# A change to a kernel

A Trainium2 kernel in raw Bass. Each change is traced through the code before it is run; then its result is given, and at the end why.

## The inputs

From the reference program:

~~~python
kernel_name = 'mk_seq_preln_d2_jaxref_r8_099da6'
~~~

The reference program's inputs, by name, type and shape:

~~~text
L0_attn_u: float32 [1, 2048, 128]
L0_attn_W_in: float32 [1064, 128]
L0_attn_conv_w: float32 [288, 1, 4]
L0_attn_conv_b: float32 [288]
L0_attn_dt_bias: float32 [8]
L0_attn_A_log: float32 [8]
L0_attn_D_param: float32 [8]
L0_attn_ln_gamma: float32 [256]
L0_attn_ln_beta: float32 [256]
L0_attn_W_gate: float32 [256, 256]
L0_attn_b_gate: float32 [256]
L0_attn_W_out: float32 [128, 512]
L0_ffn_ln1_w: float32 [128]
L0_ffn_ln1_b: float32 [128]
L0_ffn_ln2_w: float32 [128]
L0_ffn_ln2_b: float32 [128]
L0_ffn_Wqkv: float32 [128, 384]
L0_ffn_bqkv: float32 [384]
L0_ffn_Wo: float32 [128, 128]
L0_ffn_bo: float32 [128]
L0_ffn_gate_W: float32 [128, 8]
L0_ffn_fc1_w: float32 [8, 512, 128]
L0_ffn_fc1_b: float32 [8, 512]
L0_ffn_fc2_w: float32 [8, 128, 512]
L0_ffn_fc2_b: float32 [8, 128]
L1_attn_in_proj_w: float32 [128, 512]
L1_attn_in_proj_b: float32 [512]
L1_attn_conv_w: float32 [256, 1, 4]
L1_attn_conv_b: float32 [256]
L1_attn_x_proj_w: float32 [256, 288]
L1_attn_x_proj_b: float32 [288]
L1_attn_dt_proj_w: float32 [16, 256]
L1_attn_dt_proj_b: float32 [256]
L1_attn_D: float32 [256]
L1_attn_out_proj_w: float32 [256, 128]
L1_attn_out_proj_b: float32 [128]
L1_ffn_w1_w: float32 [512, 128]
L1_ffn_w1_s: float32 [512]
L1_ffn_w2_w: float32 [512, 128]
L1_ffn_w2_s: float32 [512]
L1_ffn_h1_w: float32 [512, 512]
L1_ffn_h1_s: float32 [512]
L1_ffn_h2_w: float32 [512, 512]
L1_ffn_h2_s: float32 [512]
L1_ffn_w3_w: float32 [128, 512]
L1_ffn_w3_s: float32 [128]
~~~

## The kernel

This version passes the check below. Parts that the changes do not touch are left out, as marked.

~~~python
from contextlib import ExitStack
import concourse.bass as bass
from concourse import mybir
F32 = mybir.dt.float32
F32R = mybir.dt.float32r
BF16 = mybir.dt.bfloat16
ALU = mybir.AluOpType
ACT = mybir.ActivationFunctionType
AX = mybir.AxisListType
P = 128
T = 2048
D = 128
BLK = 512
NB = T // BLK
TPB = BLK // P
NT = T // P
EPS = 1e-5
NEG = -1e30
H0, HD0, NS0, CONV = 8, 32, 16, 4
DI = 256
HA, HDA = 16, 8
NE, FF = 8, 512
FC = FF // P
# ... lines 24 to 26 left out
B_ROWS, B_SLOTS = 4, 2
A_NEED = 174176
CS_SLOTS = 3
# ... lines 30 to 35 stand in the diff
    ("fc1_b", NE * FC), ("in1_b", 4), ("conv1_w", 2 * CONV), ("conv1_b", 2), ("xu_b", 2), ("xdB_b", 1),
    ("dt1_b", 2), ("d1", 2), ("w1_s", HC), ("w2_s", HC), ("h1_s", HC), ("h2_s", HC), ("w3_s", 1),
    ("out1_b", 1),
# ... lines 39 to 45 left out
class Order:
    def __init__(self, eng, sem):
        self.eng, self.sem, self.n = eng, sem, 0
    def did(self, ins):
        ins.then_inc(self.sem, 1)
        self.n += 1
        return self.n
    def wait(self, n=None):
        self.eng.wait_ge(self.sem, self.n if n is None else n)
class Fillings:
    def __init__(self, banks, names, emptied):
        self.banks, self.names, self.emptied = banks, names, emptied
        self.at = {name: n for n, name in enumerate(names)}
    def bank(self, *name):
        return self.banks[self.at[name] % len(self.banks)]
    def take(self, pe, *name):
        n = self.at[name]
        if n >= len(self.banks):
            pe.wait_ge(*self.emptied(*self.names[n - len(self.banks)]))
        return self.bank(*name)
def build(nc, a):
# ... lines 67 to 73 left out
    def sb(name, shape, dt, at=None):
        size = 4 if dt in (F32, F32R) else 2
        for s in shape[1:]:
            size *= s
        size = (size + 31) // 32 * 32
        if at is None:
            at = free[0]
            free[0] += size
        t = nc.alloc_sbuf_tensor_at(name, shape, dt, offset=at + BASE)
        t_end[name] = at + size
        return t
    t_end = {}
    BASE = (nc.sbuf_base + 31) // 32 * 32
    with ctx:
        x_tok = sb("x_tok", [P, NT, D], F32)
# ... lines 89 to 94 left out
        one = sb("one", [P, 1], F32)
# ... lines 96 to 99 left out
        ln_rs = sb("ln_rs", [P, 2, TPB], F32)
        xn = sb("xn", [P, TPB, D], F32)
        xT = [sb("xT_hi", [D, BLK], F32R), sb("xT_lo", [D, BLK], F32R)]
# ... lines 103 to 111 stand in the diff
        dte = sb("dte", [P, BLK], F32)
        dtA = sb("dtA", [P, BLK], F32)
        cs_bc = sb("cs_bc", [P, CS_SLOTS, H0, P], F32)
# ... lines 115 to 123 left out
        state = sb("state", [P, 2, DI], F32)
        stmp = sb("stmp", [P, DI], F32)
        y_fm_even = sb("y_fm_even", [P, 2, BLK], F32)
        dt, cs, ecs, cdec, bdec = ([sb(f"{n}_even", [P, BLK], F32)] for n in ("dt", "cs", "ecs", "cdec", "bdec"))
        yn = sb("yn", [P, TPB, DI], F32)
        yst = sb("yst", [P, TPB, 6], F32)
        ymv = sb("ymv", [P, TPB, 2], F32)
# ... lines 131 to 136 stand in the diff
        wqkv = [sb("wqkv_hi", [P, 3, P], F32R), sb("wqkv_lo", [P, 3, P], F32R)]
        wo = sb("wo", [P, D], F32)
        bv = sb("bv", [P, D], F32)
        bo = sb("bo", [P, D], F32)
        W_END = free[0]
        xs = [xs_even, sb("xs_odd", [P, 4, BLK], F32)]
# ... lines 143 to 147 left out
        inner = sb("inner", [P, NT, D], F32)
        I_END = free[0]
        kz = sb("kz", [P, HA, T], BF16)
        qa = sb("qa", [P, HA // 2, T], BF16)
        VW = HA * (HDA + 1)
# ... lines 153 to 242 left out
        bank = [psum[:, i, :] for i in range(8)]
        s_pair = [psum[:, 0:2, :], psum[:, 2:4, :]]
        S = {n: sem(n) for n in """
            ln_var ln_rstd ln_turned ln_xn pj_act pj_dve xT_lo yn_done yg_done sg_done end_act x_mixed xT_hi
            pj_filled dec_done tok_dve turned m_done xs_ready e_done e_causal y_done state_done
            s_filled yt_filled yb_filled gate_filled out_filled conv_hist dt_done
            dt_lnd cs_done eb_done conv_done y2_done y_var y_rstd cs_saved nx_ready nx_split
# ... lines 250 to 252 left out
            gT_done gelu_done moe_added nx2_ready lg_filled gates_done gT_filled lgm_done ex8_done ew_split
            gate_in1 hid_filled slot_in2 down_done hid_gated slot_in3 ew_split_hi gate_in2 moe_copied
            moe_turned moe_pool_consts in_moe c_in_read c_u_read c_db_read c_dt_read b_saved c_mixed
# ... lines 256 to 262 stand in the diff
        def ln_stats_dve(o, dve, u, src, double=False, wait=True):
            for i in range(TPB):
                o.did(dve.bn_stats(ln_st[:, i, :], src[:, i, :]))
            o.wait()
            for i in range(TPB):
                o.did(dve.bn_aggr(ln_mv[:, i, :], ln_st[:, i, :]))
            o.wait()
            if double:
                o.did(dve.tensor_scalar(ln_ve[:, 1, :], ln_mv[:, :, 1], 1.0 + EPS, EPS * EPS, ALU.mult, ALU.add))
            dve.tensor_scalar(ln_ve[:, 0, :], ln_mv[:, :, 1], EPS, None, ALU.add).then_inc(S["ln_var"], 1)
            if wait:
                dve.wait_ge(S["ln_rstd"], u + 1)
        def ln_apply_dve(dve, u, src, dst, which):
            if u >= 1:
                dve.wait_ge(S["ln_turned"], u)
            for i in range(TPB):
                ins = dve.tensor_scalar(dst[:, i, :], src[:, i, :], ln_mv[:, i, 0:1], ln_rs[:, which, i:i + 1],
                                        ALU.subtract, ALU.mult)
# ... lines 281 to 296 left out
        def mixer_parts(g):
            b, c = divmod(g, TPB)
            parts = [("end", b - 2, 4), ("front", b, 4)] if c == 0 else [("end", b - 2, 5)] if c == 1 else []
            parts += [("front", b + 1, c), ("end", b - 1, c)]
# ... lines 301 to 314 stand in the diff
        ring = Fillings(bank[0:3] + bank[5:7], [name for n in range(5) for name in mixer_fills("front", 0, n)] +
                        [name for g in range(G_END) for part in mixer_parts(g) for name in mixer_fills(*part)], mixer_emptied)
        def front_pe(pe, b, part):
            if part == 0:
                ln_pe(pe, b, ring.take(pe, "x", b, 0))
            if part in (1, 2):
# ... lines 321 to 329 stand in the diff
            b, c = divmod(g, TPB)
            cc = slice(c * P, (c + 1) * P)
            pe.wait_ge(S["dec_done"], b + 1)
# ... lines 333 to 339 left out
            pe.wait_ge(S["xs_ready"], 4 * b + 4)
            pe.transpose(turn_b[:, 0:P], xs[b % 2][:, 0, cc], ident[:, :])
            pe.transpose(turn_b[:, P:2 * P], xs[b % 2][:, 1, cc], ident[:, :])
            pe.matmul(turn_b[:, 2 * P:3 * P], xs[b % 2][0:NS0, 2, cc], xs[b % 2][0:NS0, 3, cc], start=True, stop=True).then_inc(S["turned"], 1)
# ... lines 344 to 360 left out
        def end_pe(pe, b, part):
# ... lines 362 to 377 left out
            elif part == 3:
                pe.wait_ge(S["yg_done"], 2 * b + 2)
                if b == 0:
                    pe.wait_ge(S["in_wg"], 16)
                for m in range(2):
                    out = ring.take(pe, "gate", b, m)
# ... lines 384 to 386 left out
            elif part == 4:
                pe.wait_ge(S["pj_dve"], 2 * b + 2)
                pe.wait_ge(S["y2_done"], b + 1)
                out = ring.take(pe, "out", b, 0)
                for k in range(4):
                    src = skip[:, b % 3, k, :] if k < 2 else y2[:, k - 2, :]
                    ins = pe.matmul(out[:, :], wg_raw[:, 4 + k, :], src, start=(k == 0), stop=(k == 3))
                ins.then_inc(S["out_filled"], 1)
            elif part == 5:
                out = ring.take(pe, "mix", b, 0)
                pe.wait_ge(S["end_act"], b + 1)
# ... lines 398 to 417 stand in the diff
                act.activation(dtv[:, :], pj(DTREP), ACT.Identity, bias=C("dt_bias")).then_inc(S["pj_act"], 1)
                if b >= 1:
# ... lines 420 to 426 stand in the diff
                    act.wait_ge(S["out_filled"], 2 * (b - 3) + 2)
                o.did(act.activation(dte[:, :], dta[:, :], ACT.Exp, scale=-1.0))
                o.wait()
                act.activation(dta[:, :], dte[:, :], ACT.Ln, bias=one[:, 0:1]).then_inc(S["dt_lnd"], 1)
            elif part == 3:
# ... lines 432 to 435 left out
                    act.wait_ge(S["dec_done"], b)
                act.activation(ecs[b % 2][:, :], cs[b % 2][:, :], ACT.Exp)
                for c in range(TPB):
# ... lines 439 to 447 stand in the diff
            sp.wait_ge(S["cs_done"], b + 1)
            sp.dma_start(cs_rows[b], cs[b % 2][0:P:NS0, :]).then_inc(S["cs_saved"], 16)
        def cs_load_sp(sp, g):
# ... lines 451 to 454 left out
            sp.dma_start(cs_bc[:, g % CS_SLOTS, :, :], cs_rows[b, :, c * P:(c + 1) * P].partition_broadcast(P)
# ... lines 456 to 477 left out
        def end_act(act, b, part):
            if part == 1:
                if b >= 1:
                    act.wait_ge(S["y2_done"], b)
                for half in range(2):
                    act.wait_ge(S["yb_filled"], 2 * b + half + 1)
                    act.activation(yg[:, half, :], ring.bank("yb", b, half)[:, :], ACT.Identity,
                                   scale=C("gamma", half), bias=C("beta", half)).then_inc(S["yg_done"], 1)
            elif part == 3:
                for m in range(2):
                    act.wait_ge(S["gate_filled"], 2 * b + m + 1)
                    act.activation(sg[:, m, :], ring.bank("gate", b, m)[:, :], ACT.Sigmoid,
                                   bias=C("b_gate", m)).then_inc(S["sg_done"], 1)
            elif part == 4:
                act.wait_ge(S["dt_lnd"], min(b + 3, NB))
                act.wait_ge(S["out_filled"], 2 * b + 1)
                act.activation(dte[:, :], ring.bank("out", b, 0)[:, :], ACT.Copy).then_inc(S["end_act"], 1)
        def lo_part(dve, out, value, hi):
            return dve.tensor_tensor(out, value, hi.bitcast(F32), ALU.subtract)
# ... lines 497 to 506 stand in the diff
                    ins = dve.scalar_tensor_tensor(cacc[:, j, :], convin[:, j, k:k + BLK], w, cacc[:, j, :], ALU.mult, ALU.add)
                    if k < CONV - 1:
                        conv0_at[j] = o.did(ins)
                    else:
                        ins.then_inc(S["conv_done"], 1)
        def front_early_dve(o, dve, b, part):
# ... lines 513 to 516 left out
            elif part == 2:
                dve.wait_ge(S["conv_hist"], b + 1)
                if b >= 1:
                    dve.wait_ge(S["xs_ready"], 4 * b)
                conv0_dve(o, dve, b, (0, 1))
            elif part == 3:
                dve.wait_ge(S["dt_lnd"], b + 1)
                o.did(dve.scalar_tensor_tensor(dt[b % 2][:, :], dtv[:, :], 0.0, dta[:, :], ALU.max, ALU.add))
                o.wait()
                dve.tensor_scalar(dtA[:, :], dt[b % 2][:, :], a_neg[:, 0:1], None, ALU.mult).then_inc(S["dt_done"], 1)
# ... lines 527 to 529 left out
                for c in range(TPB):
                    cc = slice(c * P, (c + 1) * P)
                    ins = dve.tensor_tensor_scan(cs[b % 2][:, cc], one[:, 0:1].broadcast_to([P, P]), dtA[:, cc], 0.0,
                                                 ALU.mult, ALU.add)
                ins.then_inc(S["cs_done"], 1)
                conv0_dve(o, dve, b, (2, 3))
        def front_late_dve(o, dve, b, part):
            if part == 0:
                if b == 0:
                    dve.memset(convin[:, :, 0:CONV - 1], 0.0).then_inc(S["conv_hist"], 1)
                else:
                    dve.tensor_copy(convin[:, :, 0:CONV - 1], convin[:, :, BLK:BLK + CONV - 1]).then_inc(S["conv_hist"], 1)
            elif part == 2:
# ... lines 543 to 550 stand in the diff
                ln_pool(pool, b)
            elif part == 3:
                if b >= 2:
                    pool.wait_ge(S["state_done"], TPB * (b - 1) + 1)
                pool.wait_ge(S["xs_ready"], 4 * b + 2)
                pool.wait_ge(S["eb_done"], b + 1)
                o.did(pool.tensor_tensor(bdec[b % 2][:, :], xs[b % 2][:, 2, :], eb[:, :], ALU.mult))
                pool.tensor_tensor(cdec[b % 2][:, :], xs[b % 2][:, 3, :], ecs[b % 2][:, :], ALU.mult).then_inc(S["dec_done"], 1)
        def end_pool(o, pool, b, part):
# ... lines 560 to 562 left out
            elif part == 3:
# ... lines 564 to 566 left out
                pool.tensor_tensor(y2[:, :, :], sg[:, :, :], yg[:, :, :], ALU.mult).then_inc(S["y2_done"], 1)
        def chunk_front_dve(dve, g):
# ... lines 569 to 573 left out
            dve.tensor_scalar(ncs_tok[:, s, :], turn_a[:, P:2 * P:NS0], -1.0, None, ALU.mult).then_inc(S["tok_dve"], 1)
# ... lines 575 to 577 left out
            dve.tensor_tensor(xdt[:, s, :, :], turn_b[:, 0:2 * P].rearrange("p (h d) -> p h d", h=H0),
                              dt_tok[:, s, :].unsqueeze(2).broadcast_to([P, H0, HD0]), ALU.mult).then_inc(S["tok_dve"], 1)
        def chunk_mid_dve(dve, g):
            s = g % 2
            for half in range(2):
                hs = slice(4 * half, 4 * half + 4)
                dve.wait_ge(S["e_causal"], 2 * g + half + 1)
                dve.tensor_tensor(mdec[:, s, hs, :], edec[:, s, hs, :],
                                  turn_b[:, 2 * P:3 * P].unsqueeze(1).broadcast_to([P, 4, P]), ALU.mult).then_inc(S["m_done"], 1)
        def chunk_back_dve(o, dve, g):
# ... lines 588 to 595 left out
            dve.tensor_tensor(stmp[:, :], ys_bank[:, 2 * P:4 * P], headmask[:, :, :].rearrange("p h d -> p (h d)"),
                              ALU.mult).then_inc(S["y_done"], 1)
            dve.wait_ge(S["y_done"], g + 1)
            dve.scalar_tensor_tensor(state[:, (g + 1) % 2, :], state[:, g % 2, :], ecs[b % 2][:, (c + 1) * P - 1:(c + 1) * P],
                                     stmp[:, :], ALU.mult, ALU.add).then_inc(S["state_done"], 1)
        def end_early_dve(o, dve, b, part):
# ... lines 602 to 607 left out
            o.wait()
            for i in range(TPB):
                o.did(dve.bn_aggr(ymv[:, i, :], yst[:, i, :]))
            o.wait()
# ... lines 612 to 663 left out
        def qkv_act(act, b):
# ... lines 665 to 667 left out
            act.activation(nx[:, :], bank[0][:, :], ACT.Identity, scale=C("ln1_w"), bias=C("ln1_b")).then_inc(S["nx_ready"], 1)
            for j, bias in enumerate(("bq", "bk")):
# ... lines 670 to 672 left out
                act.activation(qk_f[:, j, :], bank[1 + j][:, :], ACT.Identity, bias=C(bias)).then_inc(S["qk_evac"], 1)
# ... lines 674 to 773 left out
        def take(pe, *name):
            n = fill_at[name]
            if n >= 3:
                pe.wait_ge(*emptied(fills[n - 3]))
            return ring_m[n % 3]
# ... lines 779 to 805 left out
        def mneg_dve(o, dve, k):
# ... lines 807 to 812 left out
            dve.tensor_scalar(mneg[:, k % 2, :], mneg[:, k % 2, :], -1.0, None, ALU.mult).then_inc(S["mneg_done"], 1)
# ... lines 814 to 857 left out
        def probs_act(act, k, kp, hh):
# ... lines 859 to 865 left out
            act.activation(probs[:, st % 2, hh, :, lo:], s_pair[n % 2][:, :, lo:], ACT.Exp, scale=SCALE).then_inc(S["p_done"], 1)
        def values_pe(pe, k, kp, j):
# ... lines 868 to 875 left out
            for hh in range(4):
                at = kt * VW + (4 * grp + hh) * (HDA + 1)
# ... lines 878 to 1046 left out
        def route_act(act, kind, b):
            if kind == "nx":
# ... lines 1049 to 1052 left out
                act.activation(nx2f[:, :], tail_bank("route_x", b)[:, :], ACT.Identity, scale=C("ln2_w"),
                               bias=C("ln2_b")).then_inc(S["nx2_ready"], 1)
# ... lines 1055 to 1060 left out
        def route_stats_dve(o, dve, b):
            dve.wait_ge(S["att_done"], b + 1)
            ln_stats_dve(o, dve, 2 * NB + b, inner[:, b * TPB:(b + 1) * TPB, :], wait=False)
# ... lines 1064 to 1075 left out
        def route_top2_dve(o, dve, b):
# ... lines 1077 to 1087 left out
            o.wait(n_max - 1)
            o.did(dve.tensor_tensor(equal[:, :, :, :], equal[:, :, :, :], lower8[:, :, :].unsqueeze(1).broadcast_to(shape), ALU.mult))
            o.wait(n_max)
            dve.tensor_tensor(lg[:, :, :], lg[:, :, :], lgm[:, :, :].broadcast_to([P, TPB, NE]), ALU.subtract).then_inc(S["lgm_done"], 1)
            o.wait()
            o.did(dve.tensor_tensor(above[:, :, :, :], above[:, :, :, :], equal[:, :, :, :], ALU.add))
            o.wait()
            o.did(dve.tensor_reduce(rank[:, :, :], above[:, :, :, :], AX.X, ALU.add))
            o.wait()
        def route_gates_dve(o, dve, b):
            dve.wait_ge(S["ex8_done"], b + 1)
            o.did(dve.scalar_tensor_tensor(rank[:, :, :], rank[:, :, :], 1.5, ex8[:, :, :], ALU.is_lt, ALU.mult))
            o.wait()
            o.did(dve.tensor_reduce(lgm[:, :, 0], rank[:, :, :], AX.X, ALU.add))
            o.wait()
            o.did(dve.reciprocal(lgm[:, :, 0], lgm[:, :, 0]))
            o.wait()
            if b >= 1:
                dve.wait_ge(S["gT_filled"], b)
            dve.tensor_tensor(gates[:, :, :], rank[:, :, :], lgm[:, :, :].broadcast_to([P, TPB, NE]),
                              ALU.mult).then_inc(S["gates_done"], 1)
# ... lines 1109 to 1130 left out
        def experts_act(act, n):
# ... lines 1132 to 1134 left out
            for m in range(FC):
                act.wait_ge(S["hid_filled"], FC * n + m + 1)
                act.activation(hid[:, n % HID_SLOTS, m, :], moe_fill.bank("hid", n, m)[:, :], ACT.Gelu,
                               bias=C("fc1_b", FC * e + m)).then_inc(S["gelu_done"], 1)
        def experts_dve(dve, n):
            dve.wait_ge(gate_in[n % G_SLOTS], 16 * (n // G_SLOTS + 1))
            for half in range(2):
                dve.wait_ge(S["gelu_done"], FC * n + FC // 2 * (half + 1))
                part = hid[:, n % HID_SLOTS, FC // 2 * half:FC // 2 * (half + 1), :]
                dve.tensor_tensor(part, part, gate_bc[n % G_SLOTS][:, :].unsqueeze(1).broadcast_to([P, FC // 2, BLK]),
                                  ALU.mult).then_inc(S["hid_gated"], 1)
        def split_weights_act(act, e):
            act.wait_ge(slot_in[e % EW_SLOTS], 16 * (e // EW_SLOTS + 1))
            act.activation(ew_hi[e % EW_SLOTS][:, :, :], ew_raw[e % EW_SLOTS][:, 0:FC, :], ACT.Copy).then_inc(S["ew_split_hi"], 1)
# ... lines 1149 to 1167 left out
        def moe_sp(sp):
# ... lines 1169 to 1178 left out
            for n in range(3, N_UNITS):
# ... lines 1180 to 1184 left out
                if n == 5:
                    sp.dma_start(sw[:, :, :], a["scan"].rearrange("p (j m) -> p j m", m=P)).then_inc(S["in_sw"], 16)
                    sp.dma_start(out1_b[:, :], a["out1_b"].partition_broadcast(P)).then_inc(S["in_sw"], 16)
# ... lines 1188 to 1193 left out
        def experts_copy_act(act, b):
# ... lines 1195 to 1197 left out
            act.activation(moe_sb[:, b % 2, :], bank[b][:, :], ACT.Copy).then_inc(S["moe_copied"], 1)
# ... lines 1199 to 1272 left out
        def moe_pool(o, pool):
            pool.wait_ge(S["s_scores"], 4 * step_base[14])
            o.did(pool.memset(lower8[:, :, :], 1.0))
            o.wait()
# ... lines 1277 to 1333 left out
        def scan_take(pe, kind, b, j):
            first = b == 0 and kind != "out"
            if first:
                pe.wait_ge(S["moe_copied"], scan_fill0.at[kind, b, j] % 2 + 1)
            return (scan_fill0 if first else scan_fill1).take(pe, kind, b, j)
        def scan_front_pe(pe, b, part):
            if part == "turn":
                ln_pe(pe, LN_C + b, scan_take(pe, "x", b, 0))
            elif part in ("x", "z"):
                if b == 0:
                    pe.wait_ge(S["in_sw"], 32)
                pe.wait_ge(S["xT_hi"], NB + b + 1)
# ... lines 1346 to 1365 left out
        def scan_front_act(o, act, b, part):
            if part == "apply":
# ... lines 1368 to 1370 left out
                for i in range(TPB):
                    ins = act.activation(xn[:, i, :], x_tok[:, b * TPB + i, :], ACT.Identity, scale=ln_rs[:, 0, i:i + 1],
                                         bias=ln_nb[:, i:i + 1])
                ins.then_inc(S["ln_xn"], 1)
            elif part == "hi":
                act.wait_ge(S["ln_turned"], LN_C + b + 1)
                if b >= 1:
                    act.wait_ge(S["c_in_filled"], 4 * b)
# ... lines 1379 to 1385 stand in the diff
                    act.wait_ge(S["c_in_filled"], 4 * b + j + 1)
                    act.activation(cin1[:, j, CONV - 1:], scan_bank("in", b, j)[:, :], ACT.Identity,
                                   bias=C("in1_b", j)).then_inc(S["c_in_read"], 1)
            elif part == "tap":
                for j in range(2):
# ... lines 1391 to 1394 left out
                    act.activation(scan_bank("cv", b, j)[:, :], cin1[:, j, 0:BLK], ACT.Identity,
                                   scale=C("conv1_w", CONV * j)).then_inc(S["c_tap"], 1)
            elif part == "z":
                if b >= 2:
                    act.wait_ge(S["y1_ready"], b - 1)
                for j in range(2):
                    act.wait_ge(S["c_in_filled"], 4 * b + j + 3)
                    act.activation(sz1[b % 2][:, j, :], scan_bank("in", b, 2 + j)[:, :], ACT.Silu,
# ... lines 1403 to 1409 stand in the diff
            elif part == "u":
                if b >= 2:
                    act.wait_ge(S["c_out_filled"], b - 1)
                for m in range(2):
                    act.wait_ge(S["c_u_filled"], 2 * b + m + 1)
                    act.activation(u1[:, b % 2, m, :], scan_bank("u", b, m)[:, :], ACT.Identity,
                                   bias=C("xu_b", m)).then_inc(S["c_u_read"], 1)
            elif part == "db":
# ... lines 1418 to 1421 left out
                act.activation(dB[:, :], scan_bank("db", b, 0)[:, :], ACT.Identity,
                               bias=C("xdB_b")).then_inc(S["c_db_read"], 1)
            elif part == "dt":
                for m in range(2):
                    act.wait_ge(S["c_dt_filled"], 2 * b + m + 1)
                    act.activation(dv1[:, m, :], scan_bank("dt", b, m)[:, :], ACT.Identity,
                                   bias=C("dt1_b", m)).then_inc(S["c_dt_read"], 1)
            else:
                act.wait_ge(S["c_dt_read"], 2 * b + 2)
                o.did(act.activation(da1[:, :, :], dv1[:, :, :], ACT.Abs))
                o.wait()
                o.did(act.activation(da1[:, :, :], da1[:, :, :], ACT.Exp, scale=-1.0))
                o.wait()
                act.activation(da1[:, :, :], da1[:, :, :], ACT.Ln, bias=one[:, 0:1]).then_inc(S["dt_lnd"], 1)
        conv1_at = {}
        def scan_front_dve(o, dve, b, part):
            if part == "stats":
# ... lines 1439 to 1441 left out
                o.wait()
                for i in range(TPB):
                    o.did(dve.bn_aggr(ln_mv[:, i, :], ln_st[:, i, :]))
                o.wait()
                if b == 0:
                    dve.memset(cin1[:, :, 0:CONV - 1], 0.0).then_inc(S["conv_hist"], 1)
                o.did(dve.tensor_scalar(ln_ve[:, 1, :], ln_mv[:, :, 0], -1.0, None, ALU.mult))
                o.wait()
                dve.tensor_scalar(ln_ve[:, 0, :], ln_mv[:, :, 1], EPS, None, ALU.add).then_inc(S["ln_var"], 1)
            elif part in ("conv0", "conv1"):
                for k in (1, 2) if part == "conv0" else (3,):
                    for j in range(2):
# ... lines 1454 to 1456 left out
                        else:
                            o.wait(conv1_at[j])
# ... lines 1459 to 1461 left out
                        else:
                            ins.then_inc(S["conv_done"], 1)
# ... lines 1464 to 1469 left out
            else:
                o.wait()
                for m in range(2):
                    dve.wait_ge(S["c_u_read"], 2 * b + m + 1)
                    dve.scalar_tensor_tensor(du[:, b % 2, m, :], scan_bank("u", b, m)[:, :], C("xu_b", m), delta[:, b % 2, m, :],
                                             ALU.add, ALU.mult).then_inc(S["delta_ready"], 1)
# ... lines 1476 to 1482 left out
        def state_act(act, b, n):
# ... lines 1484 to 1488 left out
            act.activation(decay[k % 2], delta[:, b % 2, :, :], ACT.Exp, scale=-float(n + 1)).then_inc(S["decay_done"], 1)
# ... lines 1490 to 1492 left out
        def b_load_sp(sp, at):
            b, g = divmod(at, NS1 // B_ROWS)
            sp.wait_ge(S["b_saved"], 16 * (NB + b + 1))
            if at >= B_SLOTS:
                sp.wait_ge(S["drive_done"], B_ROWS * (at - B_SLOTS + 1))
            sp.dma_start(b_bc[:, at % B_SLOTS, :, :], b_rows[b, B_ROWS * g:B_ROWS * (g + 1), :].partition_broadcast(P)
                         ).then_inc(slot_in[at % B_SLOTS], 16)
# ... lines 1500 to 1513 left out
        def state_pool(pool, b, n):
            k = NS1 * b + n
            if n % B_ROWS == 0:
                at = k // B_ROWS
                pool.wait_ge(slot_in[at % B_SLOTS], B_FROM + 16 * (at // B_SLOTS + 1))
# ... lines 1519 to 1523 left out
            pool.tensor_tensor(drive[:, k % 2, :, :], du[:, b % 2, :, :], rows.unsqueeze(1).broadcast_to([P, 2, BLK]),
                               ALU.mult).then_inc(S["drive_done"], 1)
        def scan_front_pool(o, pool, b, part):
            pool.wait_ge(S["ln_var"], LN_C + b + 1)
            o.did(pool.tensor_tensor(ln_rs[:, 0, :], ln_ve[:, 0, :], mhalf[:, 0:TPB], ALU.pow))
            o.wait()
            pool.tensor_tensor(ln_nb[:, :], ln_ve[:, 1, :], ln_rs[:, 0, :], ALU.mult).then_inc(S["ln_rstd"], 1)
# ... lines 1531 to 1542 left out
        def state_last_act(act, b, n):
            k = NS1 * b + n
            act.wait_ge(S["scanned"], k + 1)
            act.activation(hlast[:, n, :], hst[:, k % HBUF, :, BLK - 1], ACT.Copy).then_inc(S["hlast_done"], 1)
        def scan_y_dve(o, dve, b):
# ... lines 1548 to 1551 left out
            for j in range(2):
                o.wait(n - 1 + j)
# ... lines 1554 to 1613 left out
        def scan_bias_pool(pool, b):
            pool.wait_ge(S["c_mixed"], b + 1)
            xb = x_tok[:, b * TPB:(b + 1) * TPB, :]
            pool.tensor_tensor(xb, xb, out1_b[:, :].unsqueeze(1).broadcast_to([P, TPB, D]), ALU.add).then_inc(S["x1_done"], 1)
# ... lines 1618 to 1654 left out
        def net_pe(pe):
# ... lines 1656 to 1658 left out
            for b in range(NB):
                pe.wait_ge(S["xT_lo"], b + 1)
                for m in range(HC):
                    for name, w0 in (("w1", W_1), ("w2", W_2)):
                        mm3(pe, net_fill.take(pe, name, b, m)[:, :], fweights(w0 + m), [x[:, :] for x in xT]).then_inc(S["f_filled"], 1)
# ... lines 1664 to 1683 left out
        def net_hi_act(act, b):
            act.wait_ge(S["ln_turned"], LN_D + b + 1)
            act.activation(xT[0][:, :], net_fill.bank("x", b, 0)[:, :], ACT.Copy).then_inc(S["xT_hi"], 1)
        def net_act(act):
            act.wait_ge(S["c_mixed"], NB)
            net_hi_act(act, 0)
            for b in range(NB):
                for m in range(HC):
# ... lines 1692 to 1694 left out
                    act.activation(fa[:, m % 2, :], net_fill.bank("w1", b, m)[:, :], ACT.Silu,
                                   scale=C("w1_s", m)).then_inc(S["f_a_done"], 1)
                for m in range(HC):
                    act.wait_ge(S["f_prod"], HC * b + m + 1)
                    act.activation(fhs[0][:, 0, m, :], fh[:, m, :], ACT.Copy).then_inc(S["f_hi"], 1)
                for l, scale in enumerate(("h1_s", "h2_s")):
                    for m in range(HC):
# ... lines 1702 to 1705 left out
                        act.activation(fhs[0][:, l + 1, m, :], src, ACT.Gelu, scale=C(scale, m)).then_inc(S["f_g_hi"], 1)
# ... lines 1707 to 1711 left out
                act.activation(fo[:, b % 2, :], net_fill.bank("w3", b, 0)[:, :], ACT.Identity, scale=C("w3_s")).then_inc(S["f_o_done"], 1)
# ... lines 1713 to 1717 left out
        def net_lo_dve(dve, b):
            dve.wait_ge(S["xT_hi"], 2 * NB + b + 1)
# ... lines 1720 to 1725 left out
        def net_dve(o, dve):
            net_lo_dve(dve, 0)
            for b in range(NB):
                for m in range(HC):
# ... lines 1730 to 1733 left out
                    dve.scalar_tensor_tensor(fh[:, m, :], net_fill.bank("w2", b, m)[:, :], C("w2_s", m), fa[:, m % 2, :],
                                             ALU.mult, ALU.mult).then_inc(S["f_prod"], 1)
# ... lines 1736 to 1756 left out
        def fweights_act(act, c):
            act.wait_ge(fw_in[c % 2], 16 * (c // 2 + 1))
            act.activation(fw[0][:, 4 * c:4 * c + 4, :], fw_raw[:, c % 2, :, :], ACT.Copy).then_inc(S["fw_hi"], 1)
# ... lines 1760 to 1762 left out
        block = ctx.enter_context(nc.Block())
        @block.sync
        def _(sp):
# ... lines 1766 to 1771 stand in the diff
            sp.dma_start(bv[:, :], a["bv"].partition_broadcast(P)).then_inc(S["in_wo"], 16)
            sp.dma_start(bo[:, :], a["bo"].partition_broadcast(P)).then_inc(S["in_wo"], 16)
            mixer_sp(sp)
# ... lines 1775 to 1782 left out
            for b in range(NB):
                sp.wait_ge(S["f_added"], b + 1)
                tiles = slice(b * TPB, (b + 1) * TPB)
                sp.dma_start(a["out"].rearrange("b (i p) d -> p (b i) d", p=P)[:, tiles, :], x_tok[:, tiles, :]).then_inc(S["stored"], 16)
            sp.wait_ge(S["stored"], 16 * NB)
        @block.gpsimd
        def _(pool):
            o = Order(pool, S["pool_order"])
# ... lines 1791 to 1794 left out
            o.did(pool.memset(one[:, :], 1.0))
            o.wait()
# ... lines 1797 to 1799 left out
                                     pattern=[[1, P]], channel_multiplier=-1))
            o.did(pool.affine_select(out=headmask[:, :, :], in_=headmask[:, :, :], compare_op=ALU.is_ge, fill=0.0, base=0,
                                     pattern=[[-NS0, H0], [0, HD0]], channel_multiplier=1))
# ... lines 1803 to 1809 stand in the diff
                    chunk_pool(pool, g)
                for what, b, n in sorted(mixer_parts(g), key=lambda part: part[2] != 0):
                    if what == "front":
                        front_pool(o, pool, b, n)
# ... lines 1814 to 1820 left out
            o.wait()
            o.did(pool.memset(kz[32:64, 0::2, :].bitcast(mybir.dt.uint32), 0x3F803F80))
            o.wait()
            pool.wait_ge(S["in_wo"], 64)
            for b in range(NB):
# ... lines 1826 to 1829 left out
                pool.tensor_tensor(ib, ib, bo[:, :].unsqueeze(1).broadcast_to([P, TPB, D]), ALU.add).then_inc(S["bo_added"], 1)
            moe_pool(o, pool)
        @block.scalar
        def _(act):
            o = Order(act, S["act_order"])
            act.wait_ge(S["in_x"], 32)
            act.activation(a_neg[:, :], C("a_log"), ACT.Exp).then_inc(S["a_ready"], 1)
# ... lines 1837 to 1846 left out
            act.wait_ge(S["in_wo"], 64)
            act.activation(wqkv[0][:, :, :], wqkv_raw[:, :, :], ACT.Copy).then_inc(S["qkv_split"], 1)
            act.wait_ge(S["x_mixed"], NB)
            act.activation(v9[:, :], one[:, 0:1].broadcast_to([P, NT * VW + 32]), ACT.Copy).then_inc(S["v_ones"], 1)
            act.activation(qa[:, :, :].bitcast(F32), one[:, 0:1].unsqueeze(2).broadcast_to([P, HA // 2, T // 2]), ACT.Copy,
                           scale=0.0).then_inc(S["qk_cleared"], 1)
            for b in range(NB):
                qkv_act(act, b)
                if b == 0:
                    o.did(act.activation(kz[:, 1::2, :].bitcast(F32), one[:, 0:1].unsqueeze(2).broadcast_to([P, HA // 2, T // 2]),
                                         ACT.Copy, scale=0.0))
                    o.wait()
                    act.activation(kz[96:128, 1::2, :], one[96:128, 0:1].unsqueeze(2).broadcast_to([32, HA // 2, T]),
                                   ACT.Copy).then_inc(S["qk_cleared"], 1)
# ... lines 1861 to 1865 left out
        def _(dve):
            o = Order(dve, S["dve_order"])
            dve.memset(state[:, 0, :], 0.0).then_inc(S["state_done"], 1)
            dve.wait_ge(S["consts"], 1)
            o.did(dve.tensor_copy(identb[:, :], ident[:, :]))
            dve.wait_ge(S["a_ready"], 1)
            dve.tensor_scalar(a_neg[:, :], a_neg[:, :], -1.0, None, ALU.mult).then_inc(S["consts_r"], 1)
            dve.wait_ge(S["consts_r"], 1)
# ... lines 1874 to 1895 left out
            dve.wait_ge(S["in_wo"], 64)
# ... lines 1897 to 1906 left out
        def _(pe):
            pe.wait_ge(S["consts"], 1)
            pe.wait_ge(S["consts_r"], 1)
# ... lines 1910 to 1922 left out
            pe.wait_ge(S["in_wo"], 64)
# ... lines 1924 to 1933 left out
def host_layout(x):
    import numpy as np
    win = x["L0_attn_W_in"]
    rows = [win[3 * DI:3 * DI + P], win[3 * DI + P:3 * DI + 2 * P],
            np.tile(win[4 * DI:4 * DI + NS0], (H0, 1)), np.tile(win[4 * DI + NS0:4 * DI + 2 * NS0], (H0, 1)),
            np.repeat(win[4 * DI + 2 * NS0:], NS0, axis=0),
            win[0:P], win[P:2 * P], win[DI:DI + P], win[DI + P:2 * DI]]
# ... lines 1941 to 1946 stand in the diff
    out["wo"] = x["L0_ffn_Wo"]
    out["bv"], out["bo"] = x["L0_ffn_bqkv"][2 * P:], x["L0_ffn_bo"]
    out["experts"] = np.concatenate(
        [x["L0_ffn_fc1_w"].transpose(0, 2, 1), np.stack([kxm(w.T, FC, 1) for w in x["L0_ffn_fc2_w"]])], 2)
    out["fc2_b"], out["gate_w"] = x["L0_ffn_fc2_b"], x["L0_ffn_gate_W"]
    xw, dw = x["L1_attn_x_proj_w"], x["L1_attn_dt_proj_w"]
    xdb = np.zeros((DI, P), np.float32)
    xdb[:, 0:2 * NS1] = xw[:, 0:2 * NS1]
    dtw = np.zeros((P, DI), np.float32)
# ... lines 1956 to 1959 left out
    out["net"] = np.concatenate([x["L1_ffn_w1_w"].T, x["L1_ffn_w2_w"].T, kxm(x["L1_ffn_h1_w"].T, HC, HC),
                                 kxm(x["L1_ffn_h2_w"].T, HC, HC), kxm(x["L1_ffn_w3_w"].T, HC, 1)], 1)
    def vec(v, n):
        return np.asarray(v).reshape(n, P).T
    cw = x["L0_attn_conv_w"][:, 0, :]
# ... lines 1965 to 2000 left out
~~~

## The check

Each version is built for the chip and then run in the instruction-level simulator with its race detector on. The run must end, and the outputs must be finite and agree with the reference within bounds. A version can fail by a data race, a semaphore race, a deadlock, NaN or inf, wrong values, a read of memory that it has not written, or a refusal by the build. The simulator fills memory that was never written with NaN and refuses most reads of bytes that still belong to an earlier tile. The race detector takes semaphore waits and drains, with what follows from them, as order. Queue order serves between TensorE's matmuls and transposes, except in the row-tile case below; on another engine it does not order a compute instruction's write after an earlier compute instruction's read, whatever the distance. It also counts as data races, when nothing orders them, two engines on one PSUM bank and 32-partition quadrant, reads included; two matmuls from different row tiles of one tiling mode into one bank and quadrant; and two Pool instructions in which different Q7 cores both read or both write the same 16 partitions, the cores being counted from each operand's start partition. A wait on an engine's compute instruction covers its earlier compute instructions. Most reads of SBUF or PSUM bytes last written under another tensor's name are refused, padding included.

## Change 1, to the kernel above

~~~diff
--- before.py
+++ after.py
@@ -30,6 +30,8 @@
 HID = 512
 HC = HID // P
 XA, XB, BREP, CREP, DTREP, Z0A, Z0B, X0A, X0B = range(9)
+PJ_ORDER = (BREP, CREP, DTREP, Z0A, Z0B, X0A, X0B, XA, XB)
+PJ_ACT = (BREP, CREP, DTREP, Z0A, Z0B)
 _COLS = [
     ("conv0_w", 4 * CONV), ("conv0_b", 4), ("dt_bias", 1), ("a_log", 1), ("d0", 2), ("gamma", 2), ("beta", 2),
     ("b_gate", 2), ("ln1_w", 1), ("ln1_b", 1), ("ln2_w", 1), ("ln2_b", 1), ("bq", 1), ("bk", 1),
@@ -103,9 +105,10 @@
         SHARED = free[0]
         w_raw = sb("w_raw", [P, 9 * P], F32)
         wg_raw = sb("wg_raw", [P, 8, P], F32)
-        x0T = sb("x0T", [D, BLK], F32)
-        convin = sb("convin", [P, 4, CONV - 1 + BLK], F32)
-        cacc = sb("cacc", [P, 4, BLK], F32)
+        x0T = sb("x0T", [D, CONV - 1 + BLK], F32)
+        convin = sb("convin", [P, 2, CONV - 1 + BLK], F32)
+        cacc = sb("cacc", [P, 2, BLK], F32)
+        wk = sb("wk", [P, CONV, DI], F32)
         xs_even = sb("xs_even", [P, 4, BLK], F32)
         dtv = sb("dtv", [P, BLK], F32)
         dta = sb("dta", [P, BLK], F32)
@@ -131,6 +134,7 @@
         yg = sb("yg", [P, 2, BLK], F32)
         sg = sb("sg", [P, 2, BLK], F32)
         y2 = sb("y2", [P, 2, BLK], F32)
+        tap_bc = sb("tap_bc", [P, CONV, DI], F32, at=t_end["y2"] - 4096)
         free[0] = max(free[0], A_NEED)
         A_END = free[0]
         wqkv_raw = sb("wqkv_raw", [P, 3, P], F32)
@@ -256,7 +260,7 @@
             c_in_filled c_tap c_db_filled c_u_filled c_dt_filled xc_ready y1_ready
             decay_done drive_done delta_ready scanned summed hlast_done c_out_filled x1_done
             in_sw f_a_done f_prod f_g_hi f_o_done f_added fw_split f_filled f_split f_turned f_hi fw_hi in_x
-            in_win in_wg in_wo stored pool_order consts act_order a_ready dve_order consts_r
+            in_win in_taps wk_ready in_wg in_wo stored pool_order consts act_order a_ready dve_order consts_r
             """.split()}
         def C(name, j=0, w=1):
             return cols[:, COL[name] + j:COL[name] + j + w]
@@ -301,14 +305,15 @@
             return [(what, at, n) for what, at, n in parts if 0 <= at < NB and not (what == "front" and at == 0)]
         G_END = G + TPB + 2
         def mixer_fills(what, b, n):
-            return {("front", 0): [("x", b, 0)], ("front", 1): [("pj", b, j) for j in range(4)],
-                    ("front", 2): [("pj", b, j) for j in range(4, 9)],
+            return {("front", 0): [("x", b, 0)], ("front", 1): [("pj", b, j) for j in PJ_ORDER[0:2]],
+                    ("front", 2): [("pj", b, j) for j in PJ_ORDER[2:7]], ("front", 3): [("pj", b, j) for j in PJ_ORDER[7:9]],
                     ("end", 0): [("yt", b, 0), ("yt", b, 1)], ("end", 1): [("yb", b, 0), ("yb", b, 1)],
                     ("end", 3): [("gate", b, 0), ("gate", b, 1)], ("end", 4): [("out", b, 0)],
                     ("end", 5): [("mix", b, 0)]}.get((what, n), [])
         def mixer_emptied(kind, b, j):
             if kind == "pj":
-                return (S["pj_act"], 7 * b + j + 1) if j < 7 else (S["pj_dve"], 2 * b + j - 6)
+                return (S["pj_act"], 5 * b + PJ_ACT.index(j) + 1) if j in PJ_ACT else (S["xs_ready"], 4 * b + j + 3) if j <= XB \
+                    else (S["pj_dve"], 2 * b + j - 6)
             return {"x": (S["xT_hi"], b + 1), "yt": (S["yn_done"], 2 * b + j + 1), "yb": (S["yg_done"], 2 * b + j + 1),
                     "gate": (S["sg_done"], 2 * b + j + 1), "out": (S["end_act"], b + 1),
                     "mix": (S["x_mixed"], b + 1)}[kind]
@@ -321,9 +326,17 @@
                 pe.wait_ge(S["xT_hi"], b + 1)
                 if b == 0:
                     pe.wait_ge(S["in_win"], 16)
-                for j in range(4) if part == 1 else range(4, 9):
+                for j in PJ_ORDER[0:2] if part == 1 else PJ_ORDER[2:7]:
                     out = ring.take(pe, "pj", b, j)
-                    pe.matmul(out[:, :], w_raw[:, j * P:(j + 1) * P], x0T[:, :], start=True, stop=True).then_inc(S["pj_filled"], 1)
+                    pe.matmul(out[:, :], w_raw[:, j * P:(j + 1) * P], x0T[:, CONV - 1:], start=True, stop=True).then_inc(S["pj_filled"], 1)
+            if part == 3:
+                if b == 0:
+                    pe.wait_ge(S["wk_ready"], CONV)
+                for j in PJ_ORDER[7:9]:
+                    out = ring.take(pe, "pj", b, j)
+                    for k in range(CONV):
+                        ins = pe.matmul(out[:, :], wk[:, k, j * P:(j + 1) * P], x0T[:, k:k + BLK], start=(k == 0), stop=(k == CONV - 1))
+                    ins.then_inc(S["pj_filled"], 1)
         turn_a, turn_b = bank[3], bank[4]
         ys_bank = bank[7]
         def chunk_front_pe(pe, g):
@@ -398,20 +411,25 @@
                 for i in range(TPB):
                     ins = pe.transpose(out[:, i * P:(i + 1) * P], dte[:, i * P:(i + 1) * P], ident[:, :])
                 ins.then_inc(S["out_filled"], 1)
-        CONV_ORDER = (2, 3, 0, 1)
         def front_act(o, act, b, part):
             def pj(j):
-                act.wait_ge(S["pj_filled"], 9 * b + j + 1)
+                act.wait_ge(S["pj_filled"], 9 * b + PJ_ORDER.index(j) + 1)
                 return ring.bank("pj", b, j)[:, :]
             if part == 0:
                 act.wait_ge(S["ln_turned"], b + 1)
-                if b >= 1:
+                if b == 0:
+                    act.wait_ge(S["consts"], 1)
+                    act.activation(x0T[:, 0:CONV - 1], one[:, 0:1].broadcast_to([P, CONV - 1]), ACT.Copy, scale=0.0)
+                else:
                     act.wait_ge(S["pj_filled"], 9 * b)
-                act.activation(x0T[:, :], ring.bank("x", b, 0)[:, :], ACT.Copy).then_inc(S["xT_hi"], 1)
+                    act.wait_ge(S["xT_hi"], b)
+                    o.did(act.activation(x0T[:, 0:CONV - 1], x0T[:, BLK:], ACT.Copy))
+                    o.wait()
+                act.activation(x0T[:, CONV - 1:], ring.bank("x", b, 0)[:, :], ACT.Copy).then_inc(S["xT_hi"], 1)
             elif part == 1:
                 act.wait_ge(S["conv_hist"], b + 1)
-                for j in (XA, XB, BREP, CREP):
-                    act.activation(convin[:, j, CONV - 1:], pj(j), ACT.Copy).then_inc(S["pj_act"], 1)
+                for j in (BREP, CREP):
+                    act.activation(convin[:, j - BREP, CONV - 1:], pj(j), ACT.Copy).then_inc(S["pj_act"], 1)
             elif part == 2:
                 if b >= 1:
                     act.wait_ge(S["dt_done"], b)
@@ -420,7 +438,7 @@
                     act.wait_ge(S["pj_dve"], 2 * b)
                 for n, j in enumerate((Z0A, Z0B)):
                     act.activation(sz[:, n, :], pj(j), ACT.Silu).then_inc(S["pj_act"], 1)
-                act.wait_ge(S["pj_act"], 7 * b + 5)
+                act.wait_ge(S["pj_act"], 5 * b + 3)
                 o.did(act.activation(dta[:, :], dtv[:, :], ACT.Abs))
                 o.wait()
                 if b >= 3:
@@ -439,9 +457,11 @@
                     cc = slice(c * P, (c + 1) * P)
                     ins = act.activation(eb[:, cc], cs[b % 2][:, cc], ACT.Exp, scale=-1.0, bias=cs[b % 2][:, (c + 1) * P - 1:(c + 1) * P])
                 ins.then_inc(S["eb_done"], 1)
-                for n, j in enumerate(CONV_ORDER):
-                    act.wait_ge(S["conv_done"], 4 * b + n + 1)
-                    act.activation(xs[b % 2][:, j, :], cacc[:, j, :], ACT.Silu, bias=C("conv0_b", j)).then_inc(S["xs_ready"], 1)
+                for n, j in enumerate((BREP, CREP)):
+                    act.wait_ge(S["conv_done"], 2 * b + n + 1)
+                    act.activation(xs[b % 2][:, j, :], cacc[:, n, :], ACT.Silu, bias=C("conv0_b", j)).then_inc(S["xs_ready"], 1)
+                for j in (XA, XB):
+                    act.activation(xs[b % 2][:, j, :], pj(j), ACT.Silu, bias=C("conv0_b", j)).then_inc(S["xs_ready"], 1)
         cs_rows = nc.dram_tensor("cs_rows", (NB, H0, BLK), F32, kind="Internal").ap()
         cs_in = [sem(f"cs_in{n}") for n in range(CS_SLOTS)]
         def cs_save_sp(sp, b):
@@ -497,10 +517,10 @@
         conv0_at = {}
         def conv0_dve(o, dve, b, taps):
             for k in taps:
-                for j in CONV_ORDER:
-                    w = C("conv0_w", CONV * j + k)
+                for j in range(2):
+                    w = C("conv0_w", CONV * (BREP + j) + k)
                     if k == 0:
-                        dve.wait_ge(S["pj_act"], 7 * b + j + 1)
+                        dve.wait_ge(S["pj_act"], 5 * b + j + 1)
                         conv0_at[j] = o.did(dve.tensor_scalar(cacc[:, j, :], convin[:, j, 0:BLK], w, None, ALU.mult))
                         continue
                     o.wait(conv0_at[j])
@@ -543,8 +563,8 @@
                 if b >= 3:
                     dve.wait_ge(S["out_filled"], 2 * (b - 3) + 1)
                 for n in range(2):
-                    dve.wait_ge(S["pj_filled"], 9 * b + X0A + n + 1)
-                    dve.wait_ge(S["pj_act"], 7 * b + 6 + n)
+                    dve.wait_ge(S["pj_filled"], 9 * b + PJ_ORDER.index(X0A) + n + 1)
+                    dve.wait_ge(S["pj_act"], 5 * b + 4 + n)
                     dve.tensor_tensor(skip[:, b % 3, n, :], ring.bank("pj", b, X0A + n)[:, :], sz[:, n, :], ALU.mult).then_inc(S["pj_dve"], 1)
         def front_pool(o, pool, b, part):
             if part == 0:
@@ -1379,7 +1399,7 @@
                 act.activation(x1T[:, :], scan_bank("x", b, 0)[:, :], ACT.Copy).then_inc(S["xT_hi"], 1)
             elif part == "x":
                 if b >= 1:
-                    act.wait_ge(S["conv_done"], 4 * NB + 2 * b)
+                    act.wait_ge(S["conv_done"], 2 * NB + 2 * b)
                     act.activation(cin1[:, :, 0:CONV - 1], cin1[:, :, BLK:BLK + CONV - 1], ACT.Copy).then_inc(S["conv_hist"], 1)
                 act.wait_ge(S["conv_hist"], NB + b + 1)
                 for j in range(2):
@@ -1403,7 +1423,7 @@
                                    bias=C("in1_b", 2 + j)).then_inc(S["c_in_read"], 1)
             elif part == "xc":
                 for j in range(2):
-                    act.wait_ge(S["conv_done"], 4 * NB + 2 * b + j + 1)
+                    act.wait_ge(S["conv_done"], 2 * NB + 2 * b + j + 1)
                     if b >= 1:
                         act.wait_ge(S["c_u_filled"], 2 * b)
                     act.activation(xc[:, j, :], scan_bank("cv", b, j)[:, :], ACT.Silu, bias=C("conv1_b", j)).then_inc(S["xc_ready"], 1)
@@ -1766,6 +1786,7 @@
             sp.dma_start(x_tok[:, :, :], a["x"].rearrange("b (i p) d -> p (b i) d", p=P)).then_inc(S["in_x"], 16)
             sp.dma_start(cols[:, :], a["cols"]).then_inc(S["in_x"], 16)
             sp.dma_start(w_raw[:, :], a["win"]).then_inc(S["in_win"], 16)
+            sp.dma_start(tap_bc[:, :, :].rearrange("p k m -> p (k m)"), a["taps"].partition_broadcast(P)).then_inc(S["in_taps"], 16)
             sp.dma_start(wg_raw[:, :, :], a["wgo"].rearrange("p (j m) -> p j m", m=P)).then_inc(S["in_wg"], 16)
             sp.dma_start(wqkv_raw[:, :, :], a["wqkv"].rearrange("p (j m) -> p j m", m=P)).then_inc(S["in_wo"], 16)
             sp.dma_start(wo[:, :], a["wo"]).then_inc(S["in_wo"], 16)
@@ -1803,7 +1824,12 @@
             o.wait()
             pool.affine_select(out=headmask[:, :, :], in_=headmask[:, :, :], compare_op=ALU.is_ge, fill=0.0, base=NS0 - 1,
                                pattern=[[NS0, H0], [0, HD0]], channel_multiplier=-1).then_inc(S["consts"], 1)
-            for n in range(5):
+            front_pool(o, pool, 0, 0)
+            pool.wait_ge(S["in_win"], 16)
+            pool.wait_ge(S["in_taps"], 16)
+            for k in range(CONV):
+                pool.tensor_tensor(wk[:, k, :], w_raw[:, 0:DI], tap_bc[:, k, :], ALU.mult).then_inc(S["wk_ready"], 1)
+            for n in range(1, 5):
                 front_pool(o, pool, 0, n)
             for g in range(G_END):
                 if g < G:
@@ -1941,6 +1967,7 @@
     out = {"x": x["L0_attn_u"], "win": np.concatenate(rows, 0).T}
     def kxm(w, k, m):
         return w.reshape(k, P, m, P).transpose(1, 0, 2, 3).reshape(P, k * m * P)
+    out["taps"] = x["L0_attn_conv_w"][0:DI, 0, :].T.reshape(-1)
     out["wgo"] = np.concatenate([kxm(x["L0_attn_W_gate"].T, 2, 2), kxm(x["L0_attn_W_out"].T, 4, 1)], 1)
     wqkv = x["L0_ffn_Wqkv"]
     out["wqkv"] = wqkv
~~~

### Trace

1. Hunks in order.
- Constants: adds `PJ_ORDER` and `PJ_ACT`.
- SBUF: `x0T` widens to 515 columns, `convin` and `cacc` drop to 2 rows, `wk` is added, and `tap_bc` is laid at `t_end["y2"] - 4096`.
- Semaphores: `in_taps` and `wk_ready`.
- Ring: `mixer_fills` and `mixer_emptied` follow the new order.
- PE: parts 1 and 2 read `x0T[:, CONV - 1:]`; the new part 3 accumulates four taps for XA and XB.
- ACT: history columns in part 0, two copies in part 1, the count 5b+3 in part 2, and Silu straight from PSUM for XA and XB in part 3.
- DVE: `conv0_dve` covers two rows, and the skip waits are renumbered.
- Scan: `conv_done` base becomes 2*NB.
- SP: one more DMA. Pool: four products into `wk`. Host: `taps`.

2. Space. Before: x0T 2048, convin 8240 rounded to 8256, cacc 8192, in all 18496 bytes. After: 2080 + 4128 + 4096 + wk 4096 = 14400. The region shrinks by 4096, and `max(free[0], A_NEED)` still holds the floor. The later overlays stand in left-out lines. No growth arises.

3. Does `tap_bc` sit exactly on `y2`? y2 is 2*512*4 = 4096 bytes and tap_bc is 4*256*4 = 4096, so both start at the same byte. Readers of tap_bc are four Pool products, which wait `in_taps` 16 for the DMA. The first write of y2 is Pool's `pool.tensor_tensor(y2...)` in end part 3 of block 0. Pool queue order does not order a write after an earlier read. The product reads `sg`, written by ACT after `gate_filled`; PE fills the gate after `pe.wait_ge(S["wk_ready"], CONV)` in part 3 of block 0. The exact waits of end_pool stand in left-out lines, but sg must be awaited there already. That chain places all four reads before the write. Reads of y2 come after y2 is fully rewritten.

4. wk. Pool writes `wk[:, k, :]` from `w_raw[:, 0:DI]`, after `in_win` 16. Operands are all fp32 SBUF [128,256], starting at partition 0, so each core stays on its own partitions; GPSIMD is legal here. Columns 0:256 are XA and XB. Host taps are `[0:DI,0,:].T.reshape(-1)`, index k*256+m, matching `tap_bc` [P, CONV, DI]. PE reads only after four increments; the only incrementer is Pool. Can Pool stall first? `front_pool(o, pool, 0, 0)` needs `ln_var` of block 0, which does not depend on wk. No cycle.

5. Convolution values. Tap k reads `x0T[:, k:k+512]`; output t sees input t+k-3, as `convin[:, j, k:k + BLK]` did. The projection carries no bias (it was a plain Copy before), so zero history in x0T equals zero history in the projection. Flags: start at k=0 and stop at k=3 within one bank of 512 fp32, and no other group opens between them.

6. History in x0T. Block 0: ACT waits `consts`, writes columns 0:3 as one*0, then the main copy increments `xT_hi`; a wait on that covers the earlier write. Block 1: `pj_filled` >= 9 means 2+5+2 matmul groups done, the four-tap ones included, so PE no longer reads x0T. `xT_hi` >= 1 makes columns 512:515 visible. The copy to 0:3 is disjoint from its source, and `o.did`/`o.wait` then guards the overwrite of 3:515. Block 3 uses 27 and 3 the same way. Part 3 on PE has no own `xT_hi` wait, but part 1 waited earlier on the same queue.

7. Counts. pj_filled, block b: BREP 9b+1, CREP +2, DTREP +3, Z0A +4, Z0B +5, X0A +6, X0B +7, XA +8, XB +9. DVE waits 9b+5+n+1, correct. pj_act: BREP 5b+1, CREP 5b+2, DTREP 5b+3, Z0A 5b+4, Z0B 5b+5; the Abs waits 5b+3, DVE 5b+4+n, and conv tap 0 waits 5b+j+1. All match. xs_ready: BREP +1, CREP +2, XA +3, XB +4; `4 * b + j + 3` gives 3 and 4; Pool's 4b+2 still means B and C; PE's 4b+4 means all.

8. conv_done: two per block, ACT waits 2b+1 and 2b+2 and reads `cacc[:, n, :]`; 8 after the mixer. Scan uses 2*NB + 2b + j + 1 = 9 for its first, consistent. Any further use in a left-out line is not visible.

9. convin hazards. The history copy for block b+1 overwrites columns 0:3, last read by tap 2; tap 3 was issued after `o.wait(conv0_at[j])` on tap 2. ACT refills 3: only after `conv_hist` b+1, which also covers tap 3. cacc is rewritten after `xs_ready` 4b.

10. Can the ring deadlock? Names for block 0: x0, B1, C2, DT3, Z4, Z5, X0A6, X0B7, XA8, XB9. XA needs DT emptied (pj_act 3) and XB needs Z0A (4): both ACT part 2. At g=0 the x of block 1 (10) needs Z0B. At g=2 DT (13) needs XA emptied, xs_ready 3, and Z0A (14) needs XB, xs_ready 4, both from the prologue's ACT part 3.
Middle trip: c=3 takes XA, XB, gate0, gate1, needing DT, Z0A, Z0B, X0A, released at c=2. At c=0, out needs X0B, x needs XA, yt0 needs XB, yt1 needs gate0. XA is released by ACT part 3 at the preceding g, which needs `conv_done` and `cs_done` from DVE, fed by `dt_lnd` of part 2. PE's chunk front at that point already needs xs_ready 4b+4. No backward edge appears.

11. Does ACT part 3 wait for something PE issues too late? It needs PE part 3 of the same g, the relation that ACT parts 1 and 2 already have with PE. The PE and ACT main loops are left out, and so is whether PE's prologue reaches part 3; the ring's list does run `range(5)`.

12. xs WAR. ACT writes xs rows XA and XB at the same place as before; the guards at part 3's head are left out and precede both orders. PSUM reads by ACT are of banks which PE refills only after xs_ready.

13. Weighing. No fault follows from the printed lines. The riskiest new access is the y2 write over tap_bc, closed by PE's `wk_ready` wait ahead of the gate; next is x0T's history, closed by `pj_filled` 9*b plus `o.wait()`. Remaining doubt lies in hidden loops, hidden counts and overlays. The forecast is a pass.

Verdict before the run: it passes the check (chance of passing: 84 in 100).

### Result

The version passed the check. It also gave the right result on a Trainium2 chip.

## Why change 1 passed

A near version deadlocked:

~~~text
DeadlockException: Deadlock detected!
simulate(): machine quiescent with 11 timeline(s) still parked — deadlock:
  Core 0: DVE waits for ACT, ACT waits for DVE.
  Core 0: DVE is stuck at I-6034 (TensorTensor, kernel.py:1164): gelu_done (Sem171) is 112 and must be >= 114. ACT I-2628 (Activation, kernel.py:1157) would add 1, but comes 4 instructions after I-2623, where ACT is stuck; 15 more instructions would add to it.
[cut]
~~~

From that version to this one:

~~~diff
--- before.py
+++ after.py
@@ -1400,5 +1400,5 @@
             elif part == "x":
                 if b >= 1:
-                    act.wait_ge(S["conv_done"], 4 * NB + 2 * b)
+                    act.wait_ge(S["conv_done"], 2 * NB + 2 * b)
                     act.activation(cin1[:, :, 0:CONV - 1], cin1[:, :, BLK:BLK + CONV - 1], ACT.Copy).then_inc(S["conv_hist"], 1)
                 act.wait_ge(S["conv_hist"], NB + b + 1)
@@ -1424,5 +1424,5 @@
             elif part == "xc":
                 for j in range(2):
-                    act.wait_ge(S["conv_done"], 4 * NB + 2 * b + j + 1)
+                    act.wait_ge(S["conv_done"], 2 * NB + 2 * b + j + 1)
                     if b >= 1:
                         act.wait_ge(S["c_u_filled"], 2 * b)
~~~

The easiest place to break was the shared counter `conv_done`. In the mixer, `conv0_dve` increments it once per row at the last tap; the change cuts `for j in CONV_ORDER` (four rows) to `for j in range(2)`. So the mixer's four blocks leave 8 instead of 16. The scan part continues the same semaphore, and its ACT waits must start from that base.

`act.wait_ge(S["conv_done"], 2 * NB + 2 * b + j + 1)` keeps it right: for b=0 it asks for 9 and 10, which the scan's own DVE increments reach.

The near version kept `4 * NB`, so its first "xc" wait, at b=0, asks for 17, while the mixer gave 8 and the scan gives two per block: 16 after all four. That wait can never be met. The message fits: ACT is parked at I-2623, DVE waits for `gelu_done` 114 at 112, and ACT's next such increment comes 4 instructions later. The message as printed does not name ACT's semaphore, so that I-2623 is the `conv_done` wait is likely; the two versions differ in nothing else. The rule, that a wait's constant must equal the increments issued up to the event it stands for, comes from the code.

The trace in hindsight. Step 8 decided it: two increments per block, base 8, first scan wait 9. Its doubt about a further use in a left-out line is settled by the pass, as are the ring order of step 10 and the prologue of step 11. Step 11 is not false: "It needs PE part 3 of the same g" holds, and it says itself that the loops and PE's prologue were unseen. Step 3 rests on end_pool's hidden waits and step 12 on hidden guards. Step 9 holds in "last read by tap 2": columns 0:3 are read by taps 0, 1 and 2, while tap 3 starts at column 3; tap 3 only reads, as the history copy does, the columns 512:515. The remaining counts, recounted, hold.

To carry over. When a change lowers how often a loop increments a semaphore that a later phase goes on counting, recompute every later wait's base from the increments issued.
